# A change to a kernel

A Trainium2 kernel in Tile. Each change is traced through the code before it is run; then its result is given, and at the end why.

## The inputs

From the reference program:

~~~python
kernel_name = 'mk_conv_attn_hybrid_d4_conv_nchw256_880e36'
~~~

The reference program's inputs, by name, type and shape:

~~~text
x: float32 [2, 256, 48, 48]
L0_conv_ln_g: float32 [256]
L0_conv_ln_b: float32 [256]
L0_conv_pos_scale: float32 [1]
L0_conv_in_proj_w: float32 [1024, 256]
L0_conv_out_proj_w: float32 [256, 512]
L0_conv_conv_w_f: float32 [512, 4]
L0_conv_conv_b_f: float32 [512]
L0_conv_xproj_w_f: float32 [48, 512]
L0_conv_dtproj_w_f: float32 [512, 16]
L0_conv_dtproj_b_f: float32 [512]
L0_conv_A_log_f: float32 [512, 16]
L0_conv_D_f: float32 [512]
L0_conv_conv_w_b: float32 [512, 4]
L0_conv_conv_b_b: float32 [512]
L0_conv_xproj_w_b: float32 [48, 512]
L0_conv_dtproj_w_b: float32 [512, 16]
L0_conv_dtproj_b_b: float32 [512]
L0_conv_A_log_b: float32 [512, 16]
L0_conv_D_b: float32 [512]
L1_conv_Wqkv: float32 [256, 768]
L1_conv_bqkv: float32 [768]
L1_conv_dw_w: float32 [256, 1, 3, 3]
L1_conv_dw_b: float32 [256]
L1_conv_Wproj: float32 [256, 256]
L1_conv_bproj: float32 [256]
L1_conv_bn1_g: float32 [256]
L1_conv_bn1_b: float32 [256]
L1_conv_bn1_m: float32 [256]
L1_conv_bn1_v: float32 [256]
L1_conv_alpha1: float32 [1]
L1_conv_Wfc1: float32 [256, 2048]
L1_conv_bfc1: float32 [2048]
L1_conv_Wfc2: float32 [2048, 256]
L1_conv_bfc2: float32 [256]
L1_conv_bn2_g: float32 [256]
L1_conv_bn2_b: float32 [256]
L1_conv_bn2_m: float32 [256]
L1_conv_bn2_v: float32 [256]
L1_conv_alpha2: float32 [1]
L2_attn_W_embed: float32 [3, 768, 256]
L2_attn_b_embed: float32 [3, 768]
L2_attn_W_out: float32 [256, 768]
L2_attn_b_out: float32 [256]
L2_ffn_W_gat: float32 [256, 16]
L2_ffn_att_src: float32 [4, 4]
L2_ffn_att_dst: float32 [4, 4]
L2_ffn_b_gat: float32 [16]
L2_ffn_ln_gamma: float32 [16]
L2_ffn_ln_beta: float32 [16]
L2_ffn_W1: float32 [4, 256, 512]
L2_ffn_b1: float32 [4, 512]
L2_ffn_W2: float32 [4, 512, 256]
L2_ffn_b2: float32 [4, 256]
L2_ffn_edge_index: int32 [2, 1048576]
L3_attn_q_weight: float32 [256, 256]
L3_ffn_gate_w: float32 [256, 8]
L3_ffn_gate_b: float32 [8]
L3_ffn_w1: float32 [8, 256, 1024]
L3_ffn_b1: float32 [8, 1024]
L3_ffn_w2: float32 [8, 1024, 256]
L3_ffn_b2: float32 [8, 256]
~~~

## The kernel

This version passes the check below. Parts that the changes do not touch are left out, as marked.

~~~python
from contextlib import ExitStack
from itertools import chain, islice
import numpy as np
import concourse.bass as bass
import concourse.tile as tile
from concourse import bass_isa, mybir
from concourse._compat import with_exitstack
from concourse.masks import make_identity
F32 = mybir.dt.float32
I32 = mybir.dt.int32
BF16 = mybir.dt.bfloat16
AF = mybir.ActivationFunctionType
ALU = mybir.AluOpType
AX = mybir.AxisListType
PSUM = bass.MemoryType.PSUM
DRAM = bass.MemoryType.DRAM
P = 128
NB, C, HH, WW = 2, 256, 48, 48
L = HH * WW
T = NB * L
NT = T // P
W = 384
NCH = L // W
# ... lines 24 to 37 left out
class Env:
    def __init__(self, ctx, tc, p):
        nc = self.nc = tc.nc
        self.tc, self.p, self.n_pools = tc, p, 0
        const = ctx.enter_context(tc.tile_pool(name="const", bufs=1))
        self.const = const
        self.dram = ctx.enter_context(tc.tile_pool(name="dram", bufs=1, space=DRAM))
        self.vec = const.tile([P, _NV], F32, name="vec")
        nc.sync.dma_start(self.vec, p["vecs"])
        self.ident = const.tile([P, P], F32, name="ident")
        make_identity(nc, self.ident)
        self.mean_c = const.tile([P, P], F32, name="mean_c")
        nc.vector.memset(self.mean_c, 1.0 / C)
        self.eps = {}
        for e in (1e-5, 1e-6):
# ... lines 53 to 59 stand in the diff
            self.hmask = const.tile([P, P], F32, name="hmask")
            same_block(self, wp, self.hmask, 5, 32**-0.5)
        self.gn = const.tile([P, NB, 2, 2], F32, name="gn")
        self.st = const.tile([P, NB, 2, NCH, 6], F32, name="st")
        self.qc_d = self.dram.tile([P, NCH, 2, W], F32, name="qc_d")
        self.gm_d = self.dram.tile([3, 2, P, 2 * C], F32, name="gm_d")
        self.ub = const.tile([P, 3, 2, 2], F32, name="ub")
# ... lines 67 to 69 left out
    def v(self, name, a=0, n=None):
        off, w = _VOFF[name]
        n = w - a if n is None else n
        return self.vec[:, off + a : off + a + n]
def bc(ap, shape, axis):
    return ap.unsqueeze(axis).to_broadcast(shape)
def layernorm(E, wp, ps, src, dst, eps):
    nc = E.nc
    w = src.shape[2]
    half = wp.tile([P, w], F32, tag="ln_half", name="ln_half")
    nc.vector.tensor_tensor(half, src[:, 0, :], src[:, 1, :], ALU.add)
    yield
    mp = ps.tile([P, w], F32, tag="ln", name="ln_mean")
    nc.tensor.matmul(mp, lhsT=E.mean_c, rhs=half, start=True, stop=True)
    nc.vector.tensor_tensor(dst, src, bc(mp, [P, 2, w], 1), ALU.subtract)
# ... lines 85 to 89 left out
    vp = ps.tile([P, w], F32, tag="ln", name="ln_var")
    nc.tensor.matmul(vp, lhsT=E.mean_c, rhs=half, start=True, stop=True)
    rs = wp.tile([P, w], F32, tag="ln_rs", name="ln_rs")
    nc.scalar.activation(rs, vp, AF.Sqrt, bias=E.eps[eps])
    nc.vector.reciprocal(rs, rs)
    nc.vector.tensor_tensor(dst, dst, bc(rs, [P, 2, w], 1), ALU.mult)
    yield
# ... lines 97 to 107 stand in the diff
    mv = wp.tile([P, 2, 2], F32, tag="mv", name="mv")
    for k in range(2):
        nc.vector.bn_aggr(mv[:, k, :], E.st[:, b, k])
    pg = bank()
    nc.tensor.matmul(pg, lhsT=E.gmat, rhs=mv[:, :, 0], start=True, stop=True)
    nc.vector.tensor_copy(gm, pg)
    yield
    dv = wp.tile([P, 2], F32, tag="dv", name="dv")
    nc.vector.tensor_tensor(dv, mv[:, :, 0], gm, ALU.subtract)
    nc.vector.tensor_tensor(dv, dv, dv, ALU.mult)
    nc.vector.tensor_tensor(dv, dv, mv[:, :, 1], ALU.add)
    gv = bank()
    nc.tensor.matmul(gv, lhsT=E.gmat, rhs=dv, start=True, stop=True)
    nc.scalar.activation(gr, gv, AF.Sqrt, bias=E.eps[1e-5])
    yield
# ... lines 123 to 168 stand in the diff
        vp = hold()
        for k in range(2):
            nc.tensor.matmul(vp, lhsT=E.mean_c, rhs=sq[:, k, :], start=k == 0, stop=k == 1)
        rs = up.tile([P, 2 * C], F32, tag="rs", name="rs")[:, :W]
        nc.scalar.activation(rs, vp, AF.Sqrt, bias=E.eps[1e-5])
        for k in range(2):
            nc.scalar.activation(
                pos[:, k, :], pos[:, k, :], AF.Identity, bias=E.v("ln_b", k, 1), scale=E.v("pos_scale")
            )
        yield
        nc.vector.reciprocal(rs, rs)
        yield
        nc.vector.tensor_tensor(h, h, bc(rs, [P, 2, W], 1), ALU.mult)
        for k in range(2):
            nc.vector.scalar_tensor_tensor(
# ... lines 184 to 210 stand in the diff
    for s in "fb":
        w_x[s] = big.tile([P, DB, 48], F32, name=f"w_x{s}")
        nc.sync.dma_start(w_x[s], p[f"xproj_wT_{s}"].rearrange("(k p) m -> p k m", p=P))
        w_dt[s] = big.tile([16, 512], F32, name=f"w_dt{s}")
        nc.sync.dma_start(w_dt[s], p[f"dtproj_wT_{s}"])
        nega[s] = big.tile([P, DB * NS], F32, name=f"nega{s}")
        nc.scalar.activation(nega[s], E.v(f"A_log_{s}"), AF.Exp)
        nc.vector.tensor_scalar(nega[s], nega[s], -1.0, None, ALU.mult)
        w_d[s] = big.tile([P, DB, P], F32, name=f"w_d{s}")
        for d in range(DB):
# ... lines 221 to 241 stand in the diff
        xs = wp.tile([P, DB, W], F32, tag="xs", name="xs")
        for d in range(DB):
            px = hold()
            for k in range(4):
                o = k if fwd else 3 - k
                nc.tensor.matmul(
# ... lines 248 to 258 stand in the diff
            nc.scalar.activation(y, y, AF.Silu)
        yield
        pj = hold()
        for d in range(DB):
# ... lines 263 to 275 stand in the diff
                pd, lhsT=w_dt[s][:, d * P : (d + 1) * P], rhs=pr[0:16, :], start=True, stop=True
            )
            nc.scalar.activation(ex[:, d, :], pd, AF.Abs, bias=E.v(f"dt_b_{s}", d, 1))
# ... lines 279 to 309 stand in the diff
            w_eo = []
            for k in range(3):
                rows = slice((z * 3 + k) * P, (z * 3 + k + 1) * P)
                t = up.tile([P, 2, W], F32, tag=("pos", "h", "sq")[k], name="w_eo")
                t = t.rearrange("p k w -> p (k w)")[:, : 2 * C]
                nc.sync.dma_start(t[:, 0:C], p["W_embed"][h, rows, :])
                nc.sync.dma_start(t[:, C:], p["W_outT"][rows, :])
                w_eo.append(t)
            yield
            pg = ps.tile([P, 2 * C], F32, tag="mm", name="pg")
            for k in range(3):
                nc.tensor.matmul(
                    pg, lhsT=w_eo[k][:, m * P : (m + 1) * P], rhs=w_eo[k], start=k == 0, stop=k == 2
                )
            if z == 0:
                part = up.tile([P, 2 * C], F32, tag="rs", name="part")
                nc.scalar.copy(part, pg)
            else:
                nc.vector.tensor_tensor(part, part, pg, ALU.add)
                nc.sync.dma_start(E.gm_d[h, m], part)
            yield
            pu = ps.tile([P, 2 * C], F32, tag="mm", name="pu")
# ... lines 332 to 345 left out
    def contexts():
        flat = w_in.rearrange("p k m -> p (k m)")
# ... lines 348 to 351 left out
        nc.scalar.activation(bkv, bkv, AF.Copy, scale=float(C))
        cx = up.tile([P, 2 * C], F32, tag="rs", name="cx")[:, :C]
        off = up.tile([P, 2], F32, tag="dv", name="off")
        nc.vector.tensor_tensor(off, E.gn[:, 0, 0], E.gn[:, 0, 1], ALU.mult)
        nc.vector.tensor_scalar(off, off, -1.0, None, ALU.mult)
# ... lines 357 to 365 stand in the diff
        for c in range(NCH):
            xn = normed(c)
            yield
            one_, two = (
                up.tile([P, 2, W], F32, tag=t, name="kv").rearrange("p k w -> p (k w)")
# ... lines 371 to 373 left out
            kv.append((one_[:, 2 * C :], two[:, 2 * C :]))
            for t in range(3):
                pk = ps.tile([P, 2 * C], F32, tag="mm", name="pk")
                for k in range(2):
                    nc.tensor.matmul(
                        pk, lhsT=xn[:, k, t * P : (t + 1) * P], rhs=wqkv[:, k, C:],
                        start=k == 0, stop=False,
                    )
                nc.tensor.matmul(pk, lhsT=E.mean_c[0:1, :], rhs=bkv, start=False, stop=True)
                nc.scalar.activation(kv[t][0], pk[:, :C], AF.Relu)
                nc.scalar.copy(kv[t][1], pk[:, C:])
                yield
            pc = ps.tile([P, C], F32, tag="mm", name="pc")
# ... lines 387 to 394 left out
            else:
                nc.vector.tensor_tensor(cx, cx, pc, ALU.add)
            yield
        cx = cx.rearrange("p (m w) -> p m w", m=2)
        nc.vector.tensor_tensor(cx, cx, bc(E.hmask, [P, 2, P], 1), ALU.mult)
        for c in range(NCH):
            xn = normed(c)
            yield
            q = up.tile([P, 2, W], F32, tag="h", name="q")
            for m in range(2):
                pq = hold()
                for k in range(2):
                    nc.tensor.matmul(
                        pq, lhsT=wqkv[:, k, m * P : (m + 1) * P], rhs=xn[:, k, :],
                        start=k == 0, stop=k == 1,
                    )
                nc.scalar.activation(q[:, m, :], pq, AF.Relu, bias=E.v("bq", m, 1))
                yield
            qc = up.tile([P, 2, W], F32, tag="sq", name="qc")
            for m in range(2):
                pi = hold()
                nc.tensor.matmul(pi, lhsT=cx[:, m, :], rhs=q[:, m, :], start=True, stop=True)
                nc.scalar.copy(qc[:, m, :], pi)
# ... lines 418 to 529 stand in the diff
    nc.gpsimd.iota(row, pattern=[[0, P]], base=0, channel_multiplier=1)
    nc.vector.tensor_single_scalar(row, row, bits, ALU.logical_shift_right)
    col = wp.tile([P, P], I32, tag="sb_col", name="sb_col")
    nc.gpsimd.iota(col, pattern=[[1, P]], base=0, channel_multiplier=0)
    nc.vector.tensor_single_scalar(col, col, bits, ALU.logical_shift_right)
    nc.vector.tensor_tensor(out, row, col, ALU.is_equal)
    nc.vector.tensor_scalar(out, out, value, None, ALU.mult)
def normalize_piece(E, wp, ps, c, eps=1e-5):
    cs = slice(c * W, (c + 1) * W)
    yield from layernorm(E, wp, ps, E.xres[:, :, cs], E.xn[:, :, cs], eps)
@with_exitstack
def layer1(ctx, E, edges):
    nc, tc, p = E.nc, E.tc, E.p
    NTB = L // P
    big = ctx.enter_context(tc.tile_pool(name="l1big", bufs=1))
    wp = ctx.enter_context(tc.tile_pool(name="l1w", bufs=2))
    gp = ctx.enter_context(tc.tile_pool(name="l1edge", bufs=1))
    lw = ctx.enter_context(tc.tile_pool(name="l1ln", bufs=1))
    wqkv = big.tile([P, 2, 768], F32, name="wqkv")
# ... lines 549 to 554 stand in the diff
    for j in "12":
        sc[j] = big.tile([P, 2], F32, name=f"sc{j}")
        of[j] = big.tile([P, 2], F32, name=f"of{j}")
        nc.scalar.activation(sc[j], E.v(f"bn{j}_v"), AF.Sqrt, bias=E.eps[1e-5])
# ... lines 559 to 561 left out
        nc.vector.tensor_tensor(of[j], E.v(f"bn{j}_b"), of[j], ALU.subtract)
        nc.vector.tensor_scalar(sc[j], sc[j], E.v(f"alpha{j}"), None, ALU.add)
    img = big.tile([P, 2, HH + 2, WW + 2], F32, name="img")
# ... lines 565 to 567 left out
    ps = ctx.enter_context(tc.tile_pool(name="l1ps", bufs=3, space=PSUM))
    pso = ctx.enter_context(tc.tile_pool(name="l1po", bufs=2, space=PSUM))
    psc = ctx.enter_context(tc.tile_pool(name="l1cx", bufs=1, space=PSUM))
    psn = ctx.enter_context(tc.tile_pool(name="l1pn", bufs=1, space=PSUM))
    n_list = 0
    def group_norm(b, c, n):
        ts = slice(b * L + c * W, b * L + (c + n) * W)
# ... lines 575 to 587 left out
    run(group_stats(E, wp, lambda: ps.tile([P, 2], F32, tag="mm", name="pg"), 1))
# ... lines 589 to 597 left out
        pk = ps.tile([P, 512], F32, tag="mm", name="pk")
# ... lines 599 to 620 left out
    for b in range(NB):
        xb = E.xres[:, :, b * L : (b + 1) * L]
        xn = E.xn[:, :, b * L : (b + 1) * L]
# ... lines 624 to 626 left out
                pq = ps.tile([P, W], F32, tag="mm", name="pq")
# ... lines 628 to 634 left out
                pi = ps.tile([P, W], F32, tag="mm", name="pi")
# ... lines 636 to 656 left out
        def project(c, dw):
            cs = slice(c * W, (c + 1) * W)
            t1 = wp.tile([P, 2, W], F32, tag="t1", name="t1")
            for m in range(2):
                pp = ps.tile([P, W], F32, tag="mm", name="pp")
# ... lines 662 to 674 left out
        def mlp(c, t1, midway, norm):
            def up(g):
# ... lines 677 to 679 left out
                    pf = ps.tile([P, W], F32, tag="mm", name="pf")
# ... lines 681 to 687 left out
            po = [pso.tile([P, W], F32, tag="po", name=f"po{m}") for m in range(2)]
            ready = up(0)
            for g in range(16 // FG):
                hid = ready
                if g + 1 < 16 // FG:
                    ready = up(g + 1)
# ... lines 694 to 711 left out
            cs = slice(c * W, (c + 1) * W)
# ... lines 713 to 717 left out
        for c in range(NCH):
# ... lines 719 to 725 left out
            norm = normalize_piece(E, lw, psn, b * NCH + c - 1) if b * NCH + c else iter(())
# ... lines 727 to 733 left out
def layer2_attn(ctx, E):
    nc, tc, p = E.nc, E.tc, E.p
    NH = 3
    S = L // NH
    ST, HW2 = S // P, S // 2
    scale = C**-0.5
    big = ctx.enter_context(tc.tile_pool(name="l2big", bufs=1))
    xn = E.xn
# ... lines 742 to 746 left out
    wp = ctx.enter_context(tc.tile_pool(name="l2w", bufs=2))
    ps = ctx.enter_context(tc.tile_pool(name="l2ps", bufs=3, space=PSUM))
    pss = ctx.enter_context(tc.tile_pool(name="l2pss", bufs=2, space=PSUM))
    psn = ctx.enter_context(tc.tile_pool(name="l2psn", bufs=1, space=PSUM))
# ... lines 751 to 755 left out
                pq = ps.tile([P, HW2], F32, tag="mm", name="pq")
# ... lines 757 to 765 left out
    for b in range(NB):
# ... lines 767 to 770 left out
            tp = ps.tile([P, C], F32, tag="mm", name="tp")
# ... lines 772 to 774 left out
        for h in range(NH):
# ... lines 776 to 778 left out
            for t in range(ST):
# ... lines 780 to 790 left out
                pr = wp.tile([P, S], F32, tag="pr", name="pr")
                sm = wp.tile([P, 1], F32, tag="sm", name="sm")
                nc.scalar.activation(
                    pr.rearrange("p (g w) -> p g w", g=2), sp[:, :, :HW2], AF.Exp,
                    bias=mx, scale=scale, accum_out=sm,
# ... lines 796 to 801 left out
                    tp = ps.tile([P, 3, P], F32, tag="mm", name="tp")
# ... lines 803 to 811 left out
            for m in range(2):
                for g in range(2):
                    gs = slice(g * HW2, (g + 1) * HW2)
                    po = ps.tile([P, HW2], F32, tag="mm", name="po")
                    for n in range(ST):
                        nc.tensor.matmul(
                            po, lhsT=xv[:, n, m * P : (m + 1) * P], rhs=pT[:, n, gs],
# ... lines 819 to 821 left out
            for m in range(2):
                for g in range(2):
                    o = t0 + h * S + g * HW2
                    py = ps.tile([P, HW2], F32, tag="mm", name="py")
# ... lines 826 to 834 left out
                    xr = E.xres[:, m, o : o + HW2]
                    nc.gpsimd.tensor_tensor(xr, xr, y, ALU.add)
LOW = -1e30
class Edges:
    NL, SLOT, FIRST, NO = 16, 64, 16, 64
    GROUPS = 32
    FLAG = 0x10000000
    def __init__(self, ctx, E):
# ... lines 843 to 845 left out
        keep = ctx.enter_context(tc.tile_pool(name="gkept", bufs=1))
        self.slots = keep.tile([P, self.NL, self.SLOT], F32, name="slots")
        self.oth = keep.tile([P, self.NO], F32, name="oth")
        self.cnt = keep.tile([P, NT], F32, name="cnt")
        self.left = keep.tile([P, self.NL], F32, name="left")
# ... lines 851 to 858 left out
    def sort_list(self, E, wp, j):
# ... lines 860 to 862 left out
        src, dst = (p["g_edge_index"][r].rearrange("(q f) -> q f", q=P) for r in range(2))
# ... lines 864 to 887 left out
    def sort_rest(self, E, wp):
        nc = E.nc
        NL, SLOT, FIRST, EP = self.NL, self.SLOT, self.FIRST, self.EP
# ... lines 891 to 914 left out
    def count_last(self, E):
# ... lines 916 to 919 left out
        with (
            tc.tile_pool(name="gcnt", bufs=1) as wp,
            tc.tile_pool(name="gcntps", bufs=1, space=PSUM) as ps,
# ... lines 923 to 953 left out
def target_maxima(E, edges, t_src, taken, best):
    nc, tc = E.nc, E.tc
    H, F = 4, t_src.shape[1]
# ... lines 957 to 959 left out
    with (
        tc.tile_pool(name="gmax", bufs=1) as wp,
        tc.tile_pool(name="gmaxps", bufs=2, space=PSUM) as ps,
# ... lines 963 to 977 left out
                    key = wp.tile([P, 1], F32, tag="key", name="key")
# ... lines 979 to 1012 left out
def add_edges(E, pools, keys, t_src, t_dst, lo_row, hi_row, fp, beside=None):
# ... lines 1014 to 1029 left out
    got = []
# ... lines 1031 to 1088 left out
        with tc.tile_pool(name="gnode", bufs=1) as wp:
# ... lines 1090 to 1097 left out
            st = wp.tile([P, NT, F], F32, name="st")
# ... lines 1099 to 1219 left out
        with tc.tile_pool(name="gsc", bufs=1) as wp:
# ... lines 1221 to 1270 left out
def layer2_ffn(ctx, E, edges):
# ... lines 1272 to 1274 left out
    big = ctx.enter_context(tc.tile_pool(name="l2fbig", bufs=1))
    xn = E.xn
# ... lines 1277 to 1288 left out
    wp = ctx.enter_context(tc.tile_pool(name="l2fw", bufs=2))
    ps = ctx.enter_context(tc.tile_pool(name="l2fps", bufs=2, space=PSUM))
    pso = ctx.enter_context(tc.tile_pool(name="l2fpo", bufs=1, space=PSUM))
    with (
        tc.tile_pool(name="l2fln", bufs=2) as lw,
        tc.tile_pool(name="l2fpl", bufs=2, space=PSUM) as psl,
# ... lines 1295 to 1301 left out
            ph = ps.tile([P, W], F32, tag="mm", name="ph")
# ... lines 1303 to 1330 left out
    for _ in pieces(BESIDE, EARLY):
# ... lines 1332 to 1348 left out
        xr = E.xres[:, :, c * W : (c + 1) * W]
# ... lines 1350 to 1356 left out
        po = [pso.tile([P, W], F32, tag=f"po{m}", name=f"po{m}") for m in range(2)]
# ... lines 1358 to 1375 left out
    n_late = T // W - EARLY
    joined = 0
    for i in range(n_late):
        done = [EARLY + i - 1] if i else []
# ... lines 1380 to 1386 left out
class Gate:
    NX, CAP, JT, TG = 8, 720, 6, 3
# ... lines 1389 to 1393 left out
        self.wp = wp
# ... lines 1395 to 1424 left out
        self.before = wp.tile([P, NX], F32, name="before")
# ... lines 1426 to 1430 left out
        gp = ps.tile([P, self.NX], F32, tag="ln", name="gp")
        nc.tensor.matmul(gp, lhsT=self.ones, rhs=self.both, start=True, stop=True)
        nc.vector.tensor_copy(self.gsum, gp)
    def take(self, E, c, lw, psl):
        nc = E.nc
        TG, NX = self.TG, self.NX
        xtok = lw.tile([P, TG, C], F32, tag="gate_x", name="gate_x")
        raw = lw.tile([P, TG, NX], F32, tag="gate_raw", name="gate_raw")
        st = lw.tile([P, TG, 6], F32, tag="gate_st", name="gate_st")
# ... lines 1440 to 1471 left out
    def place(self, E, a, b, ps):
# ... lines 1473 to 1480 left out
            def tile(shape, dtype, name, tag=None, bufs=None):
                if shape[1] != n:
                    return self.wp.tile(shape, dtype, tag=tag, name=name, bufs=bufs)
                most = [shape[0], NT // NB] + list(shape[2:])
                return self.wp.tile(most, dtype, tag=tag, name=name)[:, :n]
        pb = wp.tile(full, F32, tag="pb", name="pb")
# ... lines 1487 to 1500 left out
        run = wp.tile(full, F32, tag="run", name="run")
# ... lines 1502 to 1546 left out
        tb = ps.tile([JP, 2, NJ], F32, tag="ln", name="tb")
# ... lines 1548 to 1564 left out
def layer3_attn(E, gate, psl):
    nc, tc, p = E.nc, E.tc, E.p
    MT = L // P
    xn = E.xn
    with (
        tc.tile_pool(name="l3big", bufs=1) as big,
        tc.tile_pool(name="l3w", bufs=3) as wp,
        tc.tile_pool(name="l3tok", bufs=2) as tok,
        tc.tile_pool(name="l3lw", bufs=2) as lw,
        tc.tile_pool(name="l3ln1", bufs=1) as ln1,
        tc.tile_pool(name="l3ps", bufs=2, space=PSUM) as ps,
        tc.tile_pool(name="l3po", bufs=3, space=PSUM) as pso,
    ):
# ... lines 1578 to 1583 left out
        for b in range(NB):
# ... lines 1585 to 1587 left out
                tp = ps.tile([P, C], F32, tag="mm", name="tp")
# ... lines 1589 to 1595 left out
                    pq = ps.tile([P, W], F32, tag="mm", name="pq")
# ... lines 1597 to 1602 left out
            for c in range(NCH):
                po = [pso.tile([P, W], F32, tag="po", name=f"po{m}") for m in range(2)]
                for i in range(MT):
                    sp = ps.tile([P, W], F32, tag="mm", name="sp")
# ... lines 1607 to 1613 left out
                    at = wp.tile([P, W], F32, tag="at", name="at")
# ... lines 1615 to 1620 left out
                for m in range(2):
                    xr = E.xres[:, m, t0 + c * W : t0 + (c + 1) * W]
# ... lines 1623 to 1631 left out
def layer3(ctx, E):
# ... lines 1633 to 1637 left out
    keep = ctx.enter_context(tc.tile_pool(name="l3keep", bufs=1))
# ... lines 1639 to 1655 left out
    ready = weights(0)
    with (
        tc.tile_pool(name="l3gate", bufs=1) as gp,
        tc.tile_pool(name="l3ln", bufs=1, space=PSUM) as psl,
# ... lines 1660 to 1664 left out
    with (
        tc.tile_pool(name="l3x", bufs=2) as wp,
        tc.tile_pool(name="l3xps", bufs=2, space=PSUM) as ps,
    ):
# ... lines 1669 to 1691 left out
        for e in range(NX):
            w1, w2, b2 = ready
            if e + 1 < NX:
                ready = weights(e + 1)
# ... lines 1696 to 1716 left out
                    py = ps.tile([JP, C], F32, tag="py", name="py")
# ... lines 1718 to 1744 left out
    TG = gate.TG
    with (
        tc.tile_pool(name="l3y", bufs=4) as wp,
        tc.tile_pool(name="l3yps", bufs=3, space=PSUM) as ps,
    ):
        for c in range(NT // TG):
            yt = wp.tile([P, TG, C], F32, tag="yt", name="yt")
            nc.sync.dma_start(
                yt, y_tok[c * W : (c + 1) * W, :].rearrange("(i p) d -> p i d", p=P)
            )
            for k in range(2):
                yp = ps.tile([P, W], F32, tag="yp", name="yp")
                for i in range(TG):
                    nc.tensor.transpose(
                        yp[:, i * P : (i + 1) * P], yt[:, i, k * P : (k + 1) * P], E.ident
                    )
                xr = E.xres[:, k, c * W : (c + 1) * W]
                nc.vector.tensor_tensor(xr, xr, yp, ALU.add)
def store_out(E):
    out = E.p["out"].rearrange("b (k p) n -> p b k n", p=P)
    for b in range(NB):
        for c in range(NCH):
            E.nc.sync.dma_start(
                out[:, b, :, c * W : (c + 1) * W],
                E.xres[:, :, b * L + c * W : b * L + (c + 1) * W],
            )
@with_exitstack
# ... lines 1772 to 1778 stand in the diff
            layer1(E, edges)
            with tc.tile_pool(name="gedge", bufs=1) as wp:
                edges.sort_rest(E, wp)
# ... lines 1782 to 1788 stand in the diff
    inv = f(1.0) / np.power(f(10000.0), np.arange(0, C, 2, dtype=f) / f(C))
    s = inv.astype(f)[:, None] * np.arange(L, dtype=f)[None, :]
    return np.concatenate([np.sin(s), np.cos(s)], axis=0).astype(f)
def lay_out(i):
# ... lines 1793 to 1796 left out
    def one(a):
        return np.broadcast_to(np.asarray(a).reshape(1, 1), (P, 1))
    l0, l1 = "L0_conv_", "L1_conv_"
    v = {
        "pos_scale": one(i[l0 + "pos_scale"]), "ln_g": cols(i[l0 + "ln_g"]), "ln_b": cols(i[l0 + "ln_b"]),
        "bq": cols(np.asarray(i[l1 + "bqkv"])[:C]), "dw_w": cols(np.asarray(i[l1 + "dw_w"]).reshape(C, 9)),
        "alpha1": one(i[l1 + "alpha1"]), "alpha2": one(i[l1 + "alpha2"]),
# ... lines 1804 to 1807 left out
    for s in "fb":
        for n, src in (("conv_w", "conv_w"), ("conv_b", "conv_b"), ("dt_b", "dtproj_b"), ("A_log", "A_log"), ("D", "D")):
            v[f"{n}_{s}"] = cols(i[f"{l0}{src}_{s}"])
# ... lines 1811 to 1844 left out
~~~

## The check

Each version is built for the chip and then run in the instruction-level simulator with its race detector on. The run must end, and the outputs must be finite and agree with the reference within bounds. A version can fail by a data race, a semaphore race, a deadlock, NaN or inf, wrong values, a read of memory that it has not written, or a refusal by the build. The simulator fills memory that was never written with NaN and refuses most reads of bytes that still belong to an earlier tile. Tile gives a tile its slot at its first write; tiles of one tag take their slots in the order in which the code first writes them, while other ready work may be reordered; a deadlock over slots is found when the kernel is built.

## Change 1, to the kernel above

~~~diff
--- before.py
+++ after.py
@@ -53,7 +53,7 @@
             t = const.tile([P, 1], F32, name=f"eps{len(self.eps)}")
             nc.vector.memset(t, e)
             self.eps[e] = t
-        self.xres = const.tile([P, 2, T], F32, name="xres")
+        self.x1_d = [self.dram.tile([P, 2, L], F32, name=f"x1_d{b}") for b in range(NB)]
         self.gmat = const.tile([P, P], F32, name="gmat")
         with tc.tile_pool(name="envw", bufs=1) as wp:
             same_block(self, wp, self.gmat, 3, 1.0 / 8)
@@ -97,11 +97,6 @@
 def run(steps):
     for _ in steps:
         pass
-def piece_stats(E, b, c):
-    for k in range(2):
-        at = b * L + c * W
-        E.nc.vector.bn_stats(E.st[:, b, k, c, :], E.xres[:, k, at : at + W])
-        yield
 def group_stats(E, wp, bank, b):
     nc = E.nc
     gm, gr = E.gn[:, b, 0], E.gn[:, b, 1]
@@ -123,46 +118,49 @@
     nc.vector.reciprocal(gr, gr)
     yield
 def load_x(E, b, c):
-    xin = E.p["x"].rearrange("b (k p) n -> p b k n", p=P)
-    E.nc.sync.dma_start(
-        E.xres[:, :, b * L + c * W : b * L + (c + 1) * W], xin[:, b, :, c * W : (c + 1) * W]
-    )
+    cs = slice(c * W, (c + 1) * W)
+    E.nc.sync.dma_start(E.xres[:, :, b * L + c * W : b * L + (c + 1) * W], E.x1_d[b][:, :, cs])
 @with_exitstack
 def layer0(ctx, E):
     nc, tc, p = E.nc, E.tc, E.p
-    NS, DB = 16, 4
-    GN = 4
-    GP = ((1, 3), (2,))
-    LAG = 4
+    NS, DB, TB = 16, 4, 3
+    TILES = NS * DB
+    D = DB * P
+    EXP_AHEAD, DB_AHEAD, POOL_LAG, DVE_LAG = 4, 2, 8, 2
     big = ctx.enter_context(tc.tile_pool(name="l0big", bufs=1))
     dr = ctx.enter_context(tc.tile_pool(name="l0d", bufs=2, space=DRAM))
     wp = ctx.enter_context(tc.tile_pool(name="l0w", bufs=2))
     up = ctx.enter_context(tc.tile_pool(name="l0u", bufs=1))
-    psh = ctx.enter_context(tc.tile_pool(name="l0ps_h", bufs=4, space=PSUM))
+    psd = ctx.enter_context(tc.tile_pool(name="l0ps_d", bufs=3, space=PSUM))
     ps = ctx.enter_context(tc.tile_pool(name="l0ps_s", bufs=2, space=PSUM))
     psy = ctx.enter_context(tc.tile_pool(name="l0ps_y", bufs=1, space=PSUM))
-    load_x(E, 0, 0)
+    xin = p["x"].rearrange("b (k p) n -> p b k n", p=P)
     w_in = big.tile([P, 2, 1024], F32, name="w_in")
-    nc.sync.dma_start(w_in, p["in_proj_wT"].rearrange("(k p) m -> p k m", p=P))
     xi_d, z_d, yf_d = [], [], []
     edge = up.tile([P, DB, 3], F32, name="edge")
     nc.vector.memset(edge, 0.0)
     for b in range(NB):
         xi_d.append(E.dram.tile([P, DB, L + 6], F32, name=f"xi_d{b}"))
-        z_d.append(E.dram.tile([P, NCH, DB, W], F32, name=f"z_d{b}"))
-        yf_d.append(E.dram.tile([P, NCH, DB, W], F32, name=f"yf_d{b}"))
+        z_d.append(E.dram.tile([P, NCH, TB, D], F32, name=f"z_d{b}"))
+        yf_d.append(E.dram.tile([P, NCH, TB, D], F32, name=f"yf_d{b}"))
+    scanning = False
+    def bank():
+        pool, tag = (ps, "mm") if scanning else (psd, "db")
+        return pool.tile([P, D], F32, tag=tag, name="mm")
     def hold():
-        pool, tag = (ps, "mm") if scanning else (psh, "hs")
-        return pool.tile([P, 512], F32, tag=tag, name="mm")[:, :W]
+        return bank()[:, :W]
     def project_in(b, c):
-        src = E.xres[:, :, b * L + c * W : b * L + (c + 1) * W]
+        h = up.tile([P, 2, W], F32, tag="h", name="h")
+        nc.sync.dma_start(h, xin[:, b, :, c * W : (c + 1) * W])
         pos = up.tile([P, 2, W], F32, tag="pos", name="pos")
         nc.sync.dma_start(pos, p["pos"].rearrange("(k p) n -> p k n", p=P)[:, :, c * W : (c + 1) * W])
-        h = up.tile([P, 2, W], F32, tag="h", name="h")
+        if (b, c) == (0, 0):
+            nc.sync.dma_start(w_in, p["in_proj_wT"].rearrange("(k p) m -> p k m", p=P))
+        yield
         mp = hold()
         for k in range(2):
-            nc.tensor.matmul(mp, lhsT=E.mean_c, rhs=src[:, k, :], start=k == 0, stop=k == 1)
-        nc.vector.tensor_tensor(h, src, bc(mp, [P, 2, W], 1), ALU.subtract)
+            nc.tensor.matmul(mp, lhsT=E.mean_c, rhs=h[:, k, :], start=k == 0, stop=k == 1)
+        nc.vector.tensor_tensor(h, h, bc(mp, [P, 2, W], 1), ALU.subtract)
         sq = up.tile([P, 2, W], F32, tag="sq", name="sq")
         nc.scalar.activation(sq, h, AF.Square)
         yield
@@ -184,27 +182,31 @@
                 h[:, k, :], h[:, k, :], E.v("ln_g", k, 1), pos[:, k, :], ALU.mult, ALU.add
             )
         yield
-        for m in range(2 * DB):
+        for m in range(DB):
             px = hold()
             for k in range(2):
                 nc.tensor.matmul(
                     px, lhsT=w_in[:, k, m * P : (m + 1) * P], rhs=h[:, k, :],
                     start=k == 0, stop=k == 1,
                 )
-            xz = wp.tile([P, W], F32, tag="xz", name="xz")
+            xz = wp.tile([P, D], F32, tag="xz", name="xz")[:, :W]
             nc.scalar.copy(xz, px)
-            if m < DB:
-                nc.sync.dma_start(xi_d[b][:, m, 3 + c * W : 3 + (c + 1) * W], xz)
-            else:
-                nc.sync.dma_start(z_d[b][:, c, m - DB], xz)
+            nc.sync.dma_start(xi_d[b][:, m, 3 + c * W : 3 + (c + 1) * W], xz)
             yield
-    scanning = False
+        for j in range(TB):
+            pz = bank()
+            for k in range(2):
+                nc.tensor.matmul(
+                    pz, lhsT=h[:, k, j * P : (j + 1) * P], rhs=w_in[:, k, D:],
+                    start=k == 0, stop=k == 1,
+                )
+            xz = wp.tile([P, D], F32, tag="xz", name="xz")
+            nc.scalar.copy(xz, pz)
+            nc.sync.dma_start(z_d[b][:, c, j], xz)
+            yield
     first = project_in(0, 0)
     next(first)
     for b in range(NB):
-        for c in range(NCH):
-            if (b, c) != (0, 0):
-                load_x(E, b, c)
         nc.sync.dma_start(xi_d[b][:, :, 0:3], edge)
         nc.sync.dma_start(xi_d[b][:, :, L + 3 : L + 6], edge)
     w_x, w_dt, nega, w_d = {}, {}, {}, {}
@@ -221,21 +223,23 @@
             nc.vector.tensor_scalar(w_d[s][:, d, :], E.ident, E.v(f"D_{s}", d, 1), None, ALU.mult)
     w_out = big.tile([P, DB, C], F32, name="w_out")
     nc.sync.dma_start(w_out, p["out_proj_wT"].rearrange("(k p) m -> p k m", p=P))
-    one = big.tile([P, 2], F32, name="one")
-    nc.vector.memset(one[:, 0:1], 1.0)
-    nc.vector.memset(one[:, 1:2], -1.0)
-    state = big.tile([P, DB, NS], F32, name="state")
+    one = big.tile([P, 1], F32, name="one")
+    nc.vector.memset(one, 1.0)
+    state = big.tile([P, NS, DB], F32, name="state")
     w_cv = {}
     def taps(s):
         t = up.tile([P, DB * 4, P], F32, tag="w_cv", name="w_cv")
         for j in range(DB * 4):
             nc.scalar.activation(t[:, j, :], E.ident, AF.Copy, scale=E.v(f"conv_w_{s}", j, 1))
         return t
-    def prepare(b, s, c, got):
+    def prepare(b, s, step, c, got):
         fwd = s == "f"
         t0 = c * W
         xw = up.tile([P, DB, W + 3], F32, tag="xw", name="xw")
         nc.sync.dma_start(xw, xi_d[b][:, :, t0 + (0 if fwd else 3) : t0 + W + (3 if fwd else 6)])
+        y = wp.tile([P, TB, D], F32, tag="y", name="y")
+        if not fwd:
+            nc.sync.dma_start(y, z_d[b][:, c])
         if (b, s) not in w_cv:
             w_cv[b, s] = taps(s)
         yield
@@ -248,11 +252,9 @@
                     px, lhsT=w_cv[b, s][:, d * 4 + k, :], rhs=xw[:, d, o : o + W],
                     start=k == 0, stop=k == 3,
                 )
+                if k == 1:
+                    yield
             nc.scalar.activation(xs[:, d, :], px, AF.Identity, bias=E.v(f"conv_b_{s}", d, 1))
-            if d == 0:
-                y = wp.tile([P, DB, W], F32, tag="y", name="y")
-                if not fwd:
-                    nc.sync.dma_start(y, z_d[b][:, c])
             yield
         nc.scalar.activation(xs, xs, AF.Silu)
         if not fwd:
@@ -263,13 +265,17 @@
             nc.tensor.matmul(
                 pj[:48, :], lhsT=w_x[s][:, d, :], rhs=xs[:, d, :], start=d == 0, stop=d == DB - 1
             )
+            if d == 1:
+                yield
         pr = wp.tile([48, W], F32, tag="pr", name="pr")
         nc.scalar.copy(pr, pj[:48, :])
-        bcd = dr.tile([48, W], F32, tag="bcd", name="bcd")
-        nc.sync.dma_start(bcd[16:48, :], pr[16:48, :])
+        bcd = dr.tile([NS, W], F32, tag="bcd", name="bcd")
+        nc.sync.dma_start(bcd, pr[32:48, :])
+        got.append(dict(b=b, s=s, step=step, c=c, fwd=fwd, xs=xs, y=y, bcd=bcd))
         yield
         dt = wp.tile([P, DB, W], F32, tag="dt", name="dt")
         ex = up.tile([P, DB, W], F32, tag="ex", name="ex")
+        bt = wp.tile([P, TB, 48], F32, tag="bt", name="bt")
         for d in range(DB):
             pd = hold()
             nc.tensor.matmul(
@@ -279,31 +285,61 @@
             nc.scalar.activation(dt[:, d, :], pd, AF.Relu, bias=E.v(f"dt_b_{s}", d, 1))
             yield
         nc.scalar.activation(ex, ex, AF.Exp, scale=-1.0)
-        dtu = wp.tile([P, DB, W], F32, tag="dtu", name="dtu")
+        pb = bank()
+        for j in range(TB):
+            nc.tensor.transpose(pb[:, j * 48 : (j + 1) * 48], pr[:, j * P : (j + 1) * P], E.ident[0:48, 0:48])
+        nc.vector.tensor_copy(bt.rearrange("p j n -> p (j n)"), pb[:, : TB * 48])
+        yield
+        u = up.tile([P, DB, W], F32, tag="u", name="u")
         ln = up.tile([P, DB, W], F32, tag="ln", name="ln")
-        nc.scalar.activation(dtu, ex, AF.Identity, bias=one[:, 0:1])
+        nc.scalar.activation(u, ex, AF.Identity, bias=one)
+        nc.scalar.activation(ln, u, AF.Ln)
+        nc.vector.scalar_tensor_tensor(u, u, -1.0, ex, ALU.add, ALU.subtract)
         yield
-        nc.scalar.activation(ln, dtu, AF.Ln)
-        nc.scalar.activation(dtu, dtu, AF.Identity, bias=one[:, 1:2])
+        nc.vector.tensor_tensor(dt, dt, ln, ALU.add)
         yield
-        nc.vector.tensor_tensor(ex, ex, dtu, ALU.subtract)
-        nc.vector.tensor_tensor(dt, dt, ln, ALU.add)
-        nc.vector.tensor_tensor(dt, dt, ex, ALU.add)
+        nc.vector.tensor_tensor(dt, dt, u, ALU.subtract)
+        dtu = up.tile([P, DB, W], F32, tag="ex", name="dtu")
+        nc.gpsimd.tensor_tensor(dtu, dt, xs, ALU.mult)
         yield
-        nc.gpsimd.tensor_tensor(dtu, dt, xs, ALU.mult)
-        got.extend((b, s, c, xs, y, dt, dtu, bcd))
         yield
-    def project_out(b, c, y):
+        yield
+        dtt = wp.tile([P, TB, D], F32, tag="dtt", name="dtt")
+        for j in range(TB):
+            pt = bank()
+            for d in range(DB):
+                nc.tensor.transpose(pt[:, d * P : (d + 1) * P], dtu[:, d, j * P : (j + 1) * P], E.ident)
+            nc.scalar.copy(dtt[:, j, :], pt)
+            yield
+        got[-1].update(dt=dt, dtt=dtt, bt=bt)
+        yield
+    N_PREPARE = 27
+    def project_out(b, c, yt):
+        xo = up.tile([P, 2, W], F32, tag="xo", name="xo")
+        nc.sync.dma_start(xo, xin[:, b, :, c * W : (c + 1) * W])
+        g = up.tile([P, DB, W], F32, tag="u", name="g")
+        for j in range(TB):
+            pg = bank()
+            for d in range(DB):
+                nc.tensor.transpose(pg[:, d * P : (d + 1) * P], yt[:, j, d * P : (d + 1) * P], E.ident)
+            nc.scalar.copy(g[:, :, j * P : (j + 1) * P], pg.rearrange("p (d t) -> p d t", d=DB))
+            yield
         for m in range(2):
             po = hold()
             for d in range(DB):
                 nc.tensor.matmul(
-                    po, lhsT=w_out[:, d, m * P : (m + 1) * P], rhs=y[:, d, :],
+                    po, lhsT=w_out[:, d, m * P : (m + 1) * P], rhs=g[:, d, :],
                     start=d == 0, stop=d == DB - 1,
                 )
-            xr = E.xres[:, m, b * L + c * W : b * L + (c + 1) * W]
-            nc.vector.tensor_tensor(xr, xr, po, ALU.add)
+                if d == 1:
+                    yield
+            nc.vector.tensor_tensor(xo[:, m, :], xo[:, m, :], po, ALU.add)
             yield
+        for k in range(2):
+            nc.vector.bn_stats(E.st[:, b, k, c, :], xo[:, k, :])
+        nc.sync.dma_start(E.x1_d[b][:, :, c * W : (c + 1) * W], xo)
+        yield
+    N_OUT = 8
     def head_products():
         DT, D = 6, 768
         for h, m, z in [(h, m, z) for h in range(3) for m in range(2) for z in range(2)]:
@@ -357,9 +393,10 @@
         yield
         def normed(c):
             xn = up.tile([P, 2, W], F32, tag="pos", name="xn0")
+            nc.sync.dma_start(xn, E.x1_d[0][:, :, c * W : (c + 1) * W])
             for k in range(2):
                 nc.scalar.activation(
-                    xn[:, k, :], E.xres[:, k, c * W : (c + 1) * W], AF.Identity,
+                    xn[:, k, :], xn[:, k, :], AF.Identity,
                     bias=off[:, k : k + 1], scale=E.gn[:, 0, 1, k : k + 1],
                 )
             return xn
@@ -418,112 +455,170 @@
                 if m:
                     nc.sync.dma_start(E.qc_d[:, c], qc)
                 yield
-    def scan(step, beside, b, s, c, xs, y, dt, dtu, bcd):
-        fwd = s == "f"
-        yp = [None] * DB
-        if not fwd:
-            yf = up.tile([P, DB, W], F32, tag="ln", name="yf")
-            nc.sync.dma_start(yf, yf_d[b][:, c])
-        slot, done = 0, [0] * len(beside)
-        waiting, summed = [], [0] * DB
-        def add_state(d, hc):
-            summed[d] += 1
-            nc.tensor.matmul(yp[d], lhsT=E.ident, rhs=hc, start=False, stop=summed[d] == NS)
-            if summed[d] == NS:
-                if fwd:
-                    nc.scalar.copy(y[:, d, :], yp[d])
-                else:
-                    nc.vector.tensor_tensor(y[:, d, :], yp[d], y[:, d, :], ALU.mult)
-        at = 0
-        for d0, g in [(d0, g) for d0 in range(0, DB, 2) for g in range(NS // GN)]:
-            bb = wp.tile([P, GN, W], F32, tag="bb", name="bb")
-            nc.sync.dma_start(bb, bcd[16 + g * GN : 16 + (g + 1) * GN, :].partition_broadcast(P))
-            cc = wp.tile([P, GN, W], F32, tag="cc", name="cc")
-            nc.sync.dma_start(cc, bcd[32 + g * GN : 32 + (g + 1) * GN, :].partition_broadcast(P))
-            for d in (d0, d0 + 1):
-                db = wp.tile([P, GN, W], F32, tag="db", name="db")
-                nc.gpsimd.tensor_tensor(db, bc(dtu[:, d, :], [P, GN, W], 1), bb, ALU.mult)
-                if g == 0:
-                    while waiting and waiting[0][1] < d0:
-                        add_state(*waiting.pop(0)[1:])
-                    yp[d] = psy.tile([P, W], F32, tag=f"y{d % 2}", name=f"yp{d}")
-                    nc.tensor.matmul(
-                        yp[d], lhsT=w_d[s][:, d, :], rhs=xs[:, d, :], start=True, stop=False
-                    )
-                    if not fwd:
-                        nc.tensor.matmul(
-                            yp[d], lhsT=E.ident, rhs=yf[:, d, :], start=False, stop=False
-                        )
-                for j in range(GN):
-                    n = g * GN + j
-                    on_pool = j in GP[(g + d) % 2]
-                    hs = psh.tile([P, 512], F32, tag="hs", name="hs")[:, :W]
-                    nc.scalar.activation(
-                        hs, dt[:, d, :], AF.Exp, scale=nega[s][:, d * NS + n : d * NS + n + 1]
-                    )
-                    to = wp.tile([P, W], F32, tag="ho", name="ho", bufs=4) if on_pool else hs
-                    init = 0.0 if step == 0 else state[:, d, n : n + 1]
-                    if fwd:
-                        nc.vector.tensor_tensor_scan(to, hs, db[:, j], init, ALU.mult, ALU.add)
-                        last = to[:, W - 1 : W]
-                    else:
-                        nc.vector.tensor_tensor_scan(
-                            to[:, ::-1], hs[:, ::-1], db[:, j, ::-1], init, ALU.mult, ALU.add
-                        )
-                        last = to[:, 0:1]
-                    hc = wp.tile([P, W], F32, tag="hcp" if on_pool else "hc", name="hc", bufs=4)
-                    (nc.gpsimd if on_pool else nc.vector).tensor_tensor(hc, to, cc[:, j, :], ALU.mult)
-                    if step < NCH - 1:
-                        nc.scalar.copy(state[:, d, n : n + 1], last)
-                    while waiting and waiting[0][0] + LAG <= at:
-                        add_state(*waiting.pop(0)[1:])
-                    if on_pool:
-                        waiting.append((at, d, hc))
-                    else:
-                        add_state(d, hc)
-                    at += 1
-                    if j % 2:
-                        slot += 1
-                        for i, (steps, n_steps, end) in enumerate(beside):
-                            while done[i] * end < n_steps * slot and next(steps, beside) is not beside:
-                                done[i] += 1
-        for _, d, hc in waiting:
-            add_state(d, hc)
-        if fwd:
-            nc.sync.dma_start(yf_d[b][:, c], y)
-        for steps, _, _ in beside:
-            for _ in steps:
-                pass
     order = [
         (b, s, i, i if s == "f" else NCH - 1 - i) for b in range(NB) for s in "fb" for i in range(NCH)
     ]
     for steps in (first, project_in(0, 1)):
-        for _ in steps:
-            pass
-    ready = []
-    for _ in prepare(0, "f", 0, ready):
-        pass
+        run(steps)
+    made = []
+    run(prepare(*order[0], made))
     scanning = True
     pieces = [(0, c) for c in range(2, NCH)] + [(1, c) for c in range(NCH)]
-    after = None
     heads = chain(head_products(), contexts())
     n_late = -(-(36 + 1 + 2 * 5 * NCH) // (len(order) - 1 - len(pieces)))
-    for i, (b, s, step, c) in enumerate(order):
-        now, ready = ready, []
-        beside = [(after, 4, 8)] if after else []
+    last = len(order) * TILES
+    dbt, dbs, hes, ccs = {}, {}, {}, {}
+    later = []
+    def at_piece(k):
+        return made[k // TILES], k % TILES // DB, k % DB
+    def fetch_c(q):
+        if q * 4 * DB < last:
+            pc, n, _ = at_piece(q * 4 * DB)
+            ccs[q] = wp.tile([P, 4, W], F32, tag="cc", name="cc")
+            nc.sync.dma_start(ccs[q], pc["bcd"][n : n + 4, :].partition_broadcast(P))
+    def scale_b(g, j):
+        if g * DB < last:
+            pc, n, _ = at_piece(g * DB)
+            if j == 0:
+                dbt[g] = wp.tile([P, TB, D], F32, tag="dbt", name="dbt", bufs=3)
+            nc.gpsimd.tensor_scalar(
+                dbt[g][:, j, :], pc["dtt"][:, j, :], pc["bt"][:, j, 16 + n : 17 + n], None, ALU.mult
+            )
+    def decay(k):
+        if k < last:
+            pc, n, d = at_piece(k)
+            hes[k] = wp.tile([P, W], F32, tag="he", name="he", bufs=6)
+            nc.scalar.activation(
+                hes[k], pc["dt"][:, d, :], AF.Exp, scale=nega[pc["s"]][:, d * NS + n : d * NS + n + 1]
+            )
+    def turn_b(k):
+        if k < last:
+            d = k % DB
+            dbs[k] = psd.tile([P, D], F32, tag="db", name="db")[:, :W]
+            for j in range(TB):
+                nc.tensor.transpose(
+                    dbs[k][:, j * P : (j + 1) * P], dbt[k // DB][:, j, d * P : (d + 1) * P], E.ident
+                )
+    def begin(pc):
+        pc["yt"] = [psy.tile([P, D], F32, tag=f"y{j}", name=f"y{j}") for j in range(TB)]
+        pc["left"] = TILES
+        for j in range(TB):
+            if not pc["fwd"]:
+                nc.tensor.matmul(
+                    pc["yt"][j], lhsT=E.ident, rhs=pc["yf"][:, j, :], start=True, stop=False,
+                    skip_group_check=True,
+                )
+            for d in range(DB):
+                nc.tensor.matmul(
+                    pc["yt"][j][:, d * P : (d + 1) * P], lhsT=pc["xs"][:, d, j * P : (j + 1) * P],
+                    rhs=w_d[pc["s"]][:, d, :], start=pc["fwd"] and d == 0, stop=False,
+                    skip_group_check=True,
+                )
+    def add_state(pc, d, hc):
+        pc["left"] -= 1
+        for j in range(TB):
+            nc.tensor.matmul(
+                pc["yt"][j][:, d * P : (d + 1) * P], lhsT=hc[:, j * P : (j + 1) * P], rhs=E.ident,
+                is_transpose=True, start=False, stop=pc["left"] == 0, skip_group_check=True,
+            )
+    def end(pc):
+        assert pc["left"] == 0
+        y = pc["y"]
+        for j in range(TB):
+            if pc["fwd"]:
+                nc.scalar.copy(y[:, j, :], pc["yt"][j])
+            else:
+                nc.vector.tensor_tensor(y[:, j, :], pc["yt"][j], y[:, j, :], ALU.mult)
+        if pc["fwd"]:
+            nc.sync.dma_start(yf_d[pc["b"]][:, pc["c"]], y)
+    fetch_c(0)
+    for j in range(TB):
+        scale_b(0, j)
+    for k in range(EXP_AHEAD):
+        decay(k)
+    for j in range(TB):
+        scale_b(1, j)
+    for k in range(DB_AHEAD):
+        turn_b(k)
+    after = None
+    for i in range(len(order)):
+        pc = made[i]
+        b, s, step, c = order[i]
+        fwd = pc["fwd"]
+        k0 = i * TILES
+        if not fwd:
+            pc["yf"] = up.tile([P, TB, D], F32, tag="ln", name="yf")
+            nc.sync.dma_start(pc["yf"], yf_d[b][:, c])
+        later.append((k0 + 6, begin, (pc,)))
+        beside = []
+        if after:
+            beside.append([after, N_OUT, 8, 30, 0])
         if i + 1 < len(order):
-            nb, s2, _, c2 = order[i + 1]
-            beside.append((prepare(nb, s2, c2, ready), 15, 25))
+            beside.append([prepare(*order[i + 1], made), N_PREPARE, 0, 53, 0])
         if i < len(pieces):
-            beside.append((project_in(*pieces[i]), 12, 32))
-        elif len(pieces) <= i < len(order) - 1:
-            beside.append((islice(heads, n_late), n_late, 32))
+            beside.append([project_in(*pieces[i]), 12, 0, 62, 0])
+        elif i < len(order) - 1:
+            beside.append([islice(heads, n_late), n_late, 0, 62, 0])
         if (b, s, step) == (1, "f", 1):
-            beside.append((group_stats(E, up, lambda: hold()[:, 0:2], 0), 3, 20))
-        scan(step, beside, *now)
-        after = chain(project_out(b, c, now[4]), piece_stats(E, b, c)) if s == "b" else None
-    for _ in after:
-        pass
+            beside.append([group_stats(E, up, lambda: hold()[:, 0:2], 0), 3, 0, 40, 0])
+        for n in range(NS):
+            g = i * NS + n
+            on_pool = n % 4 != 3
+            if n % 4 == 0:
+                fetch_c(g // 4 + 1)
+            cc = ccs[g // 4][:, n % 4, :]
+            for d in range(DB):
+                k = g * DB + d
+                decay(k + EXP_AHEAD)
+                turn_b(k + DB_AHEAD)
+                if d < TB:
+                    scale_b(g + 2, d)
+                db, he = dbs.pop(k), hes.pop(k)
+                if on_pool:
+                    if d % 2 == 0:
+                        ho = wp.tile([P, 2, W], F32, tag="ho", name="ho", bufs=4)
+                    to = ho[:, d % 2, :]
+                else:
+                    to = db
+                init = 0.0 if step == 0 else state[:, n, d : d + 1]
+                if fwd:
+                    nc.vector.tensor_tensor_scan(to, he, db, init, ALU.mult, ALU.add)
+                else:
+                    nc.vector.tensor_tensor_scan(
+                        to[:, ::-1], he[:, ::-1], db[:, ::-1], init, ALU.mult, ALU.add
+                    )
+                end_at = W - 1 if fwd else 0
+                if on_pool:
+                    if d % 2:
+                        hc = wp.tile([P, 2, W], F32, tag="hcp", name="hcp", bufs=6)
+                        nc.gpsimd.tensor_tensor(hc, ho, bc(cc, [P, 2, W], 1), ALU.mult)
+                        if step < NCH - 1:
+                            nc.scalar.copy(state[:, n, d - 1 : d + 1], ho[:, :, end_at])
+                        for e in range(2):
+                            later.append((k + POOL_LAG + e, add_state, (pc, d - 1 + e, hc[:, e, :])))
+                else:
+                    hc = wp.tile([P, W], F32, tag="hc", name="hc", bufs=4)
+                    nc.vector.tensor_tensor(hc, to, cc, ALU.mult)
+                    if step < NCH - 1:
+                        nc.scalar.copy(state[:, n, d : d + 1], to[:, end_at : end_at + 1])
+                    later.append((k + DVE_LAG, add_state, (pc, d, hc)))
+                later.sort(key=lambda e: e[0])
+                while later and later[0][0] <= k:
+                    _, fn, args = later.pop(0)
+                    fn(*args)
+                slot = k - k0 + 1
+                for e in beside:
+                    steps, n_steps, s0, s1, _ = e
+                    while e[4] * (s1 - s0) < n_steps * (slot - s0) and next(steps, e) is not e:
+                        e[4] += 1
+        for e in beside:
+            run(e[0])
+        later.append((k0 + TILES + 5, end, (pc,)))
+        after = project_out(b, c, pc["y"]) if s == "b" else None
+    later.sort(key=lambda e: e[0])
+    for _, fn, args in later:
+        fn(*args)
+    run(after)
 def same_block(E, wp, out, bits, value):
     nc = E.nc
     row = wp.tile([P, P], I32, tag="sb_row", name="sb_row")
@@ -549,6 +644,8 @@
     nc.sync.dma_start(wqkv, p["Wqkv"].rearrange("(k p) m -> p k m", p=P))
     bkv = big.tile([P, 512], F32, name="bkv")
     nc.sync.dma_start(bkv, p["bqkv"][C:].partition_broadcast(P))
+    for b, c in [(1, c) for c in range(1, NCH)] + [(0, c) for c in range(NCH)]:
+        load_x(E, b, c)
     wproj = big.tile([P, 2, C], F32, name="wproj")
     nc.sync.dma_start(wproj, p["Wproj"].rearrange("(k p) m -> p k m", p=P))
     sc, of = {}, {}
@@ -1772,7 +1869,9 @@
 def hybrid_kernel(ctx: ExitStack, tc: tile.TileContext, p: dict):
     E = Env(ctx, tc, p)
     layer0(E)
-    with tc.tile_pool(name="norm", bufs=1) as pool:
+    with tc.tile_pool(name="resid", bufs=1) as held, tc.tile_pool(name="norm", bufs=1) as pool:
+        E.xres = held.tile([P, 2, T], F32, name="xres")
+        load_x(E, 1, 0)
         E.xn = pool.tile([P, 2, T], F32, name="xn")
         with ExitStack() as kept:
             edges = Edges(kept, E)
@@ -1782,7 +1881,7 @@
                 layer2_attn(E)
             layer2_ffn(E, edges)
         layer3(E)
-    store_out(E)
+        store_out(E)
 def _pos_table():
     import numpy as np
     f = np.float32
~~~

### Trace

1. Hunks in diff order.
- Env: SBUF `xres` leaves `const`; DRAM `x1_d[b]` [P,2,L] added.
- `piece_stats` removed; `bn_stats` moves into `project_out`.
- `load_x` reads `x1_d`. PSUM pool `psh` (bufs 4) becomes `psd` (bufs 3, tag "db"); `psy` gets tags y0..y2; `z_d`, `yf_d` become [P,NCH,3,512]; `project_in` loads x into `h` and issues the `w_in` load.
- z is projected token-major (`pz`, 512 columns); early `load_x` calls go.
- `one` [P,1]; `state` [P,NS,DB]; `prepare` takes `step` and requests `y` at its top.
- Extra yields; `bcd` [16,W] holds rows 32:48; `got.append` early, `update` late.
- Softplus rewritten (`u`, `ln`); transposes give `bt`, `dtt`; `dtu` on tag "ex"; `project_out` uses `xo`, `g` (tag "u"), writes `x1_d`.
- `normed` loads from `x1_d[0]`.
- Scan rewritten as one pipeline over k with `later`, `begin`, `add_state`, `end`.
- `layer1` loads 11 pieces; `hybrid_kernel` allocates `xres` in "resid", loads (1,0), and `store_out` moves inside.

2. PSUM banks in layer0: `psd` 3 × [P,512] fp32 = 3 banks, `ps` "mm" 2, `psy` y0..y2 = 3. Total 8 of 8. `turn_b` runs 2 ahead: dbs[k], [k+1], [k+2] are live, and dbs[k+2] takes the slot of dbs[k-1], whose readers were written in trip k-1. Three slots suffice.

3. SBUF bytes per partition in layer0.
- wp: xz 2×2048, y, xs, dt, dtt each 2×6144, pr 2×1536, bt about 1152, cc 12288, dbt 18432, he 9216, ho 12288, hcp 18432, hc 6144: about 134,270.
- up: h, pos, sq, xo 3072 each, rs 2048, w_cv 8192, xw 6192, ex, u, ln 6144 each: about 47,300.
- big: w_in 8192, w_out 4096, w_x 1536, w_dt 4096, w_d 4096, nega 512, state 256: about 22,800.
- const: four 512-byte masks, st 576, small items, and `vec`.
The sum is about 207,100 before `vec` and padding, against roughly 212,992. `_NV` is left out, so the total cannot be closed. Two A_log blocks, conv weights and biases give a few hundred columns, 1 to 2 KiB; it fits on the printed lines, narrowly.

4. Is `pc["dtt"]` present when first read? `scale_b(g + 2, d)` reaches the next piece at n=14, k-k0=56; `decay` at 60; `fetch_c` at n=12, k-k0=48, needing only `bcd`. The `prepare` steps are: 1 (top), 8 (conv), 1 (Silu), 1 (`d == 1`), 1 (append), 4 (dt), 1 (bt), 1, 1, 3, 3, 1 = 26, against `N_PREPARE = 27`. With 26 yields the loop `e[4]*53 < 27*slot` runs step 26 at slot 50 (25·53=1325 < 1350). With 27 it ends at slot 52. Both precede 56. The append is step 12, near slot 22, before 48.

5. Tag "y" (bufs 2). `prepare(i+1)` step 1 runs at slot 1 of piece i. For a backward piece the load `dma_start(y, z_d...)` is the first write, needing a slot of the tag. Take i=7: y(8) needs y(6)'s slot. y(6) is written by `end(6)` at k0+5 of piece 7 and read by `project_out(6)` at slots 9 to 17 of piece 7. So the load on the sync queue is held until then. Does the release depend on work behind it? Tile may reorder other ready work; what binds here is the data dependencies, the waits for slots and same-tag first-write order.

6. Follow the chain for i=7. `project_out(6)` first loads `xo` (new tag order, no cycle), then takes `pg = bank()` on "mm" and `g` on tag "u". On "mm", earlier first writes include `px` of `prepare(8)`, which need `xw` and `w_cv`, not `y`; their evacuation writes `xs`(8), needing xs(6)'s slot, freed after `begin(6)`. `g` follows u(7), freed in piece 6. `end(6)` needs the last `add_state` calls of piece 6, due up to k0+63+8+1: for n=15, `on_pool` is false (lag 2, k0+65); n=14 gives 59+9=68 = TILES+4. `end` at TILES+5 follows, so the assert holds. No cycle through y.

7. Write order on "y" at the switch from forward to backward: y(5) is forward, first written by `end(5)` at slot 6 of piece 6. y(6) is first written at slot 1 of piece 5, y(7) at slot 1 of piece 6. First-write order: y(4) (end(4), piece 5 slot 6) comes after y(6) (piece 5 slot 1); the order is y3, y6, y4, y7, y5. With two slots: y6 holds one until `project_out(6)` in piece 7. y4 takes the other and frees after its store to `yf_d`. y7 then takes that slot at the start of piece 6 and holds it until `project_out(7)` in piece 8. y5 needs a slot next, in `end(5)`.

8. Can either slot free? y6 frees only after `end(6)` and `project_out(6)`. `end(6)` reads `pc["yt"]` of piece 6, first written in `begin(6)` on tags y0..y2 of `psy` with bufs=1. That needs yt(5) released, and its reader is `nc.scalar.copy(y[:, j, :], pc["yt"][j])` in `end(5)`, which is y5's first write. Also `begin(6)` reads `yf_d[0][:, 5]`, stored from y5. So y5 waits on y6 or y7, y6 waits on y5, and y7 waits on piece 7, which follows piece 6. y7's load has z_d(0,4) ready early and precedes y5 in code order (slot 1 against k0+5), so the tag order gives it the slot first. The cycle holds on every schedule.

9. Did the passing code have this shape? There, y5 was written within scan 5 and its last `add_state` flush, before `prepare(7)` ran in scan 6; the order was y6, y5, y7, so y5 had the second slot. Deferring `end` into the next piece puts y7 ahead of y5.

10. Remaining places, briefly.
- `begin` forward: `start=True` only at d==0 clears the bank's bits; the Trainium skill, "PSUM — Partial Sum Buffer", states later matmuls without the flag overwrite where bits are clear, so disjoint columns are sound. The same page bars accumulation only for 1- or 2-byte transposes; `add_state` is fp32.
- GpSimd operands `dtt`, `bt`, `ho`, `cc`, `dt`, `xs` are all SBUF. The scan takes one PSUM tensor input, `db`.
- Softplus: u=(1+ex)-1-ex, dt+ln-u, equal to the old form.
- `bt` columns 16+n are the B rows; `bcd` rows 32:48 are C.
- `w_in`: `next(first)` issues its load before any reader.
- `x1_d[0]` is complete in piece 12; `contexts` starts after 36 head steps, from piece 10 on with n_late=8, so in piece 14, after `group_stats` in piece 13.
- `xres`: (1,0) plus 11 pieces covers all 12.

11. Weighing. The slot cycle on tag "y" at piece 5→6 (steps 7 and 8) is certain from the printed order and is found when the kernel is built. The tight SBUF total of step 3 is only a possible refusal. The forecast is a deadlock over slots reported at build.

Verdict before the run: it deadlocks (chance of passing: 9 in 100).

### Result

The version deadlocked.

~~~text
DeadlockException: Deadlock detected!
Tile xo_8823 (needed by I-8824, InstDMACopy from kernel.py::319) is waiting for a slot of tag 'xo' (without tag= or offset=, a tile's tag is its name) of pool 'l0u' (bufs=1); all of that tag's slots are held by xo_7752.
Tile w_cv_11895 (needed by I-11896, InstActivation from kernel.py::233) is waiting for a slot of tag 'w_cv' (without tag= or offset=, a tile's tag is its name) of pool 'l0u' (bufs=1); all of that tag's slots are held by w_cv_5567.
Tile h_7613 (needed by I-7614, InstDMACopy from kernel.py::154) is waiting for a slot of tag 'h' (without tag= or offset=, a tile's tag is its name) of pool 'l0u' (bufs=1); all of that tag's slots are held by h_6577.
Tile y_4536 (needed by I-6654, InstTensorCopy from kernel.py::529) is waiting for a slot of tag 'y' (without tag= or offset=, a tile's tag is its name) of pool 'l0w' (bufs=2); all of that tag's slots are held by y_5565, y_6575.
Tile y0_6676 (needed by I-6679, InstMatmult from kernel.py::507) is waiting for a slot of tag 'y0' (without tag= or offset=, a tile's tag is its name) of pool 'l0ps_y' (bufs=1); all of that tag's slots are held by y0_5680.
Tile y1_6677 (needed by I-6684, InstMatmult from kernel.py::507) is waiting for a slot of tag 'y1' (without tag= or offset=, a tile's tag is its name) of pool 'l0ps_y' (bufs=1); all of that tag's slots are held by y1_5681.
Tile y2_6678 (needed by I-6689, InstMatmult from kernel.py::507) is waiting for a slot of tag 'y2' (without tag= or offset=, a tile's tag is its name) of pool 'l0ps_y' (bufs=1); all of that tag's slots are held by y2_5682.
Tile hcp_6864 (needed by I-6865, InstTensorTensor from kernel.py::594) is waiting for a slot of tag 'hcp' (without tag= or offset=, a tile's tag is its name) of pool 'l0w' (bufs=6); all of that tag's slots are held by hcp_6589, hcp_6621, hcp_6651, hcp_6701, hcp_6725, hcp_6760.
[cut]
~~~

## Trying a fix

Steps 7 and 8 found it: `y_4536` is y5, and `y_5565` and `y_6575` are y6 and y7. The backward `z_d` load must follow `end`. The same deferral leaves the `yf` load ahead of the `yf_d` store of `end(5)`; it must follow too.

~~~diff
--- before.py
+++ after.py
@@ -239,6 +239,4 @@
         nc.sync.dma_start(xw, xi_d[b][:, :, t0 + (0 if fwd else 3) : t0 + W + (3 if fwd else 6)])
         y = wp.tile([P, TB, D], F32, tag="y", name="y")
-        if not fwd:
-            nc.sync.dma_start(y, z_d[b][:, c])
         if (b, s) not in w_cv:
             w_cv[b, s] = taps(s)
@@ -259,4 +257,5 @@
         nc.scalar.activation(xs, xs, AF.Silu)
         if not fwd:
+            nc.sync.dma_start(y, z_d[b][:, c])
             nc.scalar.activation(y, y, AF.Silu)
         yield
@@ -501,4 +500,7 @@
                 )
     def begin(pc):
+        if not pc["fwd"]:
+            pc["yf"] = up.tile([P, TB, D], F32, tag="ln", name="yf")
+            nc.sync.dma_start(pc["yf"], yf_d[pc["b"]][:, pc["c"]])
         pc["yt"] = [psy.tile([P, D], F32, tag=f"y{j}", name=f"y{j}") for j in range(TB)]
         pc["left"] = TILES
@@ -547,7 +549,4 @@
         fwd = pc["fwd"]
         k0 = i * TILES
-        if not fwd:
-            pc["yf"] = up.tile([P, TB, D], F32, tag="ln", name="yf")
-            nc.sync.dma_start(pc["yf"], yf_d[b][:, c])
         later.append((k0 + 6, begin, (pc,)))
         beside = []
~~~

The `z_d` load moves to `prepare` step 10, slot 18, behind `end` at slot 6 and the last `yt` transposes at slot 14, so y5 takes y4's freed slot. `yf` is loaded at slot 7, after the store and before the next `ln` at slot 34. No bytes are added. The narrow SBUF total and the transpose accumulation in PSUM remain risks; a pass is more likely than not. Chance of passing: 76 in 100.

The patched version passed the check.

The pass confirms the two moves together on the check; it was not run on a chip, and no run tested the `yf` hunk alone. The patch cures the fault and keeps the deferred `end`. It gives up the `z_d` prefetch from slot 1 and the `yf` load ahead of `begin`. "The backward `z_d` load must follow `end`" is too strong: a third slot for "y", 6144 bytes more, would also end the cycle. By step 3's count it would bring the total to about 213,200 bytes before `vec`, above the roughly 212,992 available, so another tag would have to shrink.

## Why change 1 failed

The rule, from Tile's slot handling and borne out by the message: a tile takes its slot at its first write, and tiles of one tag are first written in code order. In the passing kernel, scan 5 wrote its `y` before `prepare(7)` began, so two slots were enough.

The second rule is from the code, and no run isolated it: a load coded before the store of its bytes does not wait for that store. The store waits for the load instead, and the load reads what was there before.

On a chip. The build stops while the instructions are being ordered, so no program exists and nothing reaches a chip.

The trace in hindsight. The forecast was right. Steps 7 and 8 decided it.

Step 5: "slots 9 to 17" is false; `project_out` reads `y` at slots 9, 11 and 14.

Step 8: "`begin(6)` reads `yf_d[0][:, 5]`, stored from y5" is false as a wait. The load is coded before that store, so it would read unwritten DRAM, a second fault that the trace missed and that the deadlock hid. The patched version does not have it.

Step 3 rested on the left-out `_NV`. The patched version allocates the same SBUF tags and builds, which settles that doubt.

To carry over. When a change defers a tile's first write into the next loop trip, list the first writes of its tag in code order, above all where that order changes, as here at the switch from forward to backward. Check that the slots are not all held by tiles that are freed only after it. Also check that every load of the deferred result is still coded after its store.
